# Second-choice token scatter in two halves, second-layer first expert weights loaded in four steps, and outer products shared between GpSimd and VectorE

A Trainium2 kernel in raw Bass, reviewed for correctness before it was run.

## The reference

~~~python
import numpy as np
import jax
import jax.numpy as jnp
def _softmax(x, axis=-1):
    return jax.nn.softmax(x, axis=axis)
def _gelu(x):
    return jax.nn.gelu(x, approximate=True)
def _silu(x):
    return jax.nn.silu(x)
def _sigmoid(x):
    return jax.nn.sigmoid(x)
def _layernorm(x, axis=-1, eps=1e-05):
    m = jnp.mean(x, axis=axis, keepdims=True)
    v = jnp.var(x, axis=axis, keepdims=True)
    return (x - m) / jnp.sqrt(v + eps)
def _scatter_add(tgt, idx, src, axis=0):
    return tgt.at[idx].add(src)
def _segment_sum(src, seg, n):
    return jax.ops.segment_sum(src, seg, n)
kernel_name = 'mk_recurrent_d2_jaxref_r8_b607f4'
def setup_inputs(seed: int=0):
    np.random.seed(seed)
    _w = jnp.asarray
    def _L0_attn_setup():
        import jax, jax.numpy as jnp
        import numpy as np
        B, N, D, H = (4, 256, 128, 16)
        HD = D // H
        key = jax.random.key(seed)
        k1, k2, k3 = jax.random.split(key, 3)
        scale = 1.0 / np.sqrt(D)
        return {'x': jax.random.normal(k1, (B, N, D), dtype=jnp.float32), 'w_qkv': jax.random.normal(k2, (D, 3 * D), dtype=jnp.float32) * scale, 'b_qkv': jnp.zeros((3 * D,), dtype=jnp.float32), 'w_proj': jax.random.normal(k3, (D, D), dtype=jnp.float32) * scale, 'b_proj': jnp.zeros((D,), dtype=jnp.float32)}
    _L0_attn_in = _L0_attn_setup()
    def _L0_ffn_setup():
        import jax, jax.numpy as jnp
        import numpy as np
        D = 128
        F = 352
        E = 8
        TOP_K = 2
        key = jax.random.key(seed)
        ks = jax.random.split(key, 6)
        std = 0.02
        x = jax.random.normal(ks[0], (2, 256, D), dtype=jnp.float32)
        router_w = jax.random.normal(ks[1], (D, E), dtype=jnp.float32) * std
        w1 = jax.random.normal(ks[2], (E, D, F), dtype=jnp.float32) * std
        v1 = jax.random.normal(ks[3], (E, D, F), dtype=jnp.float32) * std
        w2 = jax.random.normal(ks[4], (E, F, D), dtype=jnp.float32) * std
        bias = jnp.zeros((D,), dtype=jnp.float32)
        return {'x': x, 'router_w': router_w, 'w1': w1, 'v1': v1, 'w2': w2, 'bias': bias}
    _L0_ffn_in = _L0_ffn_setup()
    def _L1_attn_setup():
        import jax, jax.numpy as jnp
        import numpy as np
        B, L, D, H = (2, 256, 128, 16)
        d = D // H
        key = jax.random.key(seed)
        ks = jax.random.split(key, 6)
        X = jax.random.normal(ks[0], (B, L, D), dtype=jnp.float32)
        scale = 0.02
        Wq = scale * jax.random.normal(ks[1], (D, D), dtype=jnp.float32)
        Wk = scale * jax.random.normal(ks[2], (D, D), dtype=jnp.float32)
        Wv = scale * jax.random.normal(ks[3], (D, D), dtype=jnp.float32)
        Wc = scale * jax.random.normal(ks[4], (D, D), dtype=jnp.float32)
        Ltri = scale * jax.random.normal(ks[5], (H, d, d), dtype=jnp.float32)
        return {'X': X, 'Wq': Wq, 'Wk': Wk, 'Wv': Wv, 'Wc': Wc, 'Ltri': Ltri}
    _L1_attn_in = _L1_attn_setup()
    def _L1_ffn_setup():
        import jax, jax.numpy as jnp
        import numpy as np
        E, K = (8, 2)
        B, S, H, F = (2, 256, 128, 512)
        EPS = 1e-12
        def _expert_ffn(xf, Wi_e, bi_e, Wg_e, bg_e, Wo_e, bo_e, g_e, b_e):
            h = jax.nn.gelu(xf @ Wi_e + bi_e, approximate=False) * jax.nn.sigmoid(xf @ Wg_e + bg_e)
            r = xf + (h @ Wo_e + bo_e)
            mu = jnp.mean(r, axis=-1, keepdims=True)
            var = jnp.mean(jnp.square(r - mu), axis=-1, keepdims=True)
            return (r - mu) * jax.lax.rsqrt(var + EPS) * g_e + b_e
        key = jax.random.key(seed)
        ks = jax.random.split(key, 8)
        s = 0.02
        return {'x': jax.random.normal(ks[0], (B, S, H), jnp.float32), 'Wr': jax.random.normal(ks[1], (H, E), jnp.float32) * s, 'br': jnp.zeros((E,), jnp.float32), 'Wi': jax.random.normal(ks[2], (E, H, F), jnp.float32) * s, 'bi': jnp.zeros((E, F), jnp.float32), 'Wg': jax.random.normal(ks[3], (E, H, F), jnp.float32) * s, 'bg': jnp.zeros((E, F), jnp.float32), 'Wo': jax.random.normal(ks[4], (E, F, H), jnp.float32) * s, 'bo': jnp.zeros((E, H), jnp.float32), 'gamma': jnp.ones((E, H), jnp.float32), 'beta': jnp.zeros((E, H), jnp.float32)}
    _L1_ffn_in = _L1_ffn_setup()
    _d = {'L0_attn_x': _L0_attn_in['x'], 'L0_attn_w_qkv': _L0_attn_in['w_qkv'], 'L0_attn_b_qkv': _L0_attn_in['b_qkv'], 'L0_attn_w_proj': _L0_attn_in['w_proj'], 'L0_attn_b_proj': _L0_attn_in['b_proj'], 'L0_ffn_router_w': _L0_ffn_in['router_w'], 'L0_ffn_w1': _L0_ffn_in['w1'], 'L0_ffn_v1': _L0_ffn_in['v1'], 'L0_ffn_w2': _L0_ffn_in['w2'], 'L0_ffn_bias': _L0_ffn_in['bias'], 'L1_attn_Wq': _L1_attn_in['Wq'], 'L1_attn_Wk': _L1_attn_in['Wk'], 'L1_attn_Wv': _L1_attn_in['Wv'], 'L1_attn_Wc': _L1_attn_in['Wc'], 'L1_attn_Ltri': _L1_attn_in['Ltri'], 'L1_ffn_Wr': _L1_ffn_in['Wr'], 'L1_ffn_br': _L1_ffn_in['br'], 'L1_ffn_Wi': _L1_ffn_in['Wi'], 'L1_ffn_bi': _L1_ffn_in['bi'], 'L1_ffn_Wg': _L1_ffn_in['Wg'], 'L1_ffn_bg': _L1_ffn_in['bg'], 'L1_ffn_Wo': _L1_ffn_in['Wo'], 'L1_ffn_bo': _L1_ffn_in['bo'], 'L1_ffn_gamma': _L1_ffn_in['gamma'], 'L1_ffn_beta': _L1_ffn_in['beta']}
    _x0 = _d['L0_attn_x']
    _d['L0_attn_x'] = jax.random.normal(jax.random.fold_in(jax.random.key(seed), 1), (8, 512, 128), dtype=_x0.dtype)
    del _x0
    return _d
def reference(L0_attn_x, L0_attn_w_qkv, L0_attn_b_qkv, L0_attn_w_proj, L0_attn_b_proj, L0_ffn_router_w, L0_ffn_w1, L0_ffn_v1, L0_ffn_w2, L0_ffn_bias, L1_attn_Wq, L1_attn_Wk, L1_attn_Wv, L1_attn_Wc, L1_attn_Ltri, L1_ffn_Wr, L1_ffn_br, L1_ffn_Wi, L1_ffn_bi, L1_ffn_Wg, L1_ffn_bg, L1_ffn_Wo, L1_ffn_bo, L1_ffn_gamma, L1_ffn_beta):
    def _L0_attn_ref(x, w_qkv, b_qkv, w_proj, b_proj):
        import jax, jax.numpy as jnp
        import numpy as np
        B, N, D, H = (4, 256, 128, 16)
        HD = D // H
        b, n, c = x.shape
        h, hd = (H, HD)
        qkv = x @ w_qkv + b_qkv
        qkv = qkv.reshape(b, n, 3, h, hd)
        q = jnp.transpose(qkv[:, :, 0], (0, 2, 1, 3))
        k = jnp.transpose(qkv[:, :, 1], (0, 2, 1, 3))
        v = jnp.transpose(qkv[:, :, 2], (0, 2, 1, 3))
        attn = jnp.einsum('bhqd,bhkd->bhqk', q, k) * hd ** (-0.5)
        attn = jax.nn.softmax(attn, axis=-1)
        out = jnp.einsum('bhqk,bhkd->bhqd', attn, v)
        out = jnp.transpose(out, (0, 2, 1, 3)).reshape(b, n, c)
        return out @ w_proj + b_proj
    def _L0_ffn_ref(x, router_w, w1, v1, w2, bias):
        import jax, jax.numpy as jnp
        import numpy as np
        D = 128
        F = 352
        E = 8
        TOP_K = 2
        B, S, d = x.shape
        xt = x.reshape(B * S, d)
        scores = jax.nn.softmax(xt @ router_w, axis=-1)
        expert_weights, expert_idx = jax.lax.top_k(scores, TOP_K)
        h = jax.nn.gelu(jnp.einsum('td,edf->tef', xt, w1), approximate=False) * jnp.einsum('td,edf->tef', xt, v1)
        y = jnp.einsum('tef,efd->ted', h, w2)
        yk = jnp.take_along_axis(y, expert_idx[:, :, None], axis=1)
        out = jnp.sum(expert_weights[:, :, None] * yk, axis=1) + bias
        return out.reshape(B, S, d)
    def _L1_attn_ref(X, Wq, Wk, Wv, Wc, Ltri):
        import jax, jax.numpy as jnp
        import numpy as np
        B, L, D, H = (2, 256, 128, 16)
        d = D // H
        Bsz, Lq, Dm = X.shape
        Q = (X @ Wq.T).reshape(Bsz, Lq, H, d)
        K = (X @ Wk.T).reshape(Bsz, Lq, H, d)
        V = (X @ Wv.T).reshape(Bsz, Lq, H, d)
        KV = jnp.einsum('blhd,blhe->blhde', K, V)
        KVc = jnp.cumsum(KV, axis=1)
        Y = jnp.einsum('blhd,blhde->blhe', Q, KVc)
        mask = jnp.tril(jnp.ones((1, d, d), dtype=X.dtype))
        Lm = Ltri * mask
        Bm = Lm @ jnp.swapaxes(Lm, -2, -1)
        Y = jnp.einsum('hed,blhd->blhe', Bm, Y)
        Y = Y.reshape(Bsz, Lq, Dm)
        return Y @ Wc.T
    def _L1_ffn_ref(x, Wr, br, Wi, bi, Wg, bg, Wo, bo, gamma, beta):
        import jax, jax.numpy as jnp
        import numpy as np
        E, K = (8, 2)
        B, S, H, F = (2, 256, 128, 512)
        EPS = 1e-12
        def _expert_ffn(xf, Wi_e, bi_e, Wg_e, bg_e, Wo_e, bo_e, g_e, b_e):
            h = jax.nn.gelu(xf @ Wi_e + bi_e, approximate=False) * jax.nn.sigmoid(xf @ Wg_e + bg_e)
            r = xf + (h @ Wo_e + bo_e)
            mu = jnp.mean(r, axis=-1, keepdims=True)
            var = jnp.mean(jnp.square(r - mu), axis=-1, keepdims=True)
            return (r - mu) * jax.lax.rsqrt(var + EPS) * g_e + b_e
        b, s, h = x.shape
        T = b * s
        xf = x.reshape(T, h)
        probs = jax.nn.softmax(xf @ Wr + br, axis=-1)
        topw, topi = jax.lax.top_k(probs, K)
        topw = topw / jnp.sum(topw, axis=-1, keepdims=True)
        c = jnp.zeros((T, E), x.dtype).at[jnp.arange(T)[:, None], topi].set(topw)
        y = jax.vmap(_expert_ffn, in_axes=(None, 0, 0, 0, 0, 0, 0, 0, 0))(xf, Wi, bi, Wg, bg, Wo, bo, gamma, beta)
        out = jnp.einsum('te,eth->th', c, y)
        return out.reshape(b, s, h)
    x = L0_attn_x
    xn = _layernorm(x, axis=-1)
    s = _L0_attn_ref(xn, L0_attn_w_qkv, L0_attn_b_qkv, L0_attn_w_proj, L0_attn_b_proj)
    g = _silu(_L0_ffn_ref(xn, L0_ffn_router_w, L0_ffn_w1, L0_ffn_v1, L0_ffn_w2, L0_ffn_bias))
    x = x + s * g
    xn = _layernorm(x, axis=-1)
    s = _L1_attn_ref(xn, L1_attn_Wq, L1_attn_Wk, L1_attn_Wv, L1_attn_Wc, L1_attn_Ltri)
    g = _silu(_L1_ffn_ref(xn, L1_ffn_Wr, L1_ffn_br, L1_ffn_Wi, L1_ffn_bi, L1_ffn_Wg, L1_ffn_bg, L1_ffn_Wo, L1_ffn_bo, L1_ffn_gamma, L1_ffn_beta))
    x = x + s * g
    return x
_drawn_inputs = setup_inputs
def setup_inputs(seed=0):
    import zlib
    import numpy as np
    out = dict(_drawn_inputs(seed))
    spreads = {'L0_attn_b_qkv': (0.0, 0.8),
     'L0_attn_b_proj': (0.0, 0.8),
     'L0_ffn_bias': (0.0, 0.8),
     'L1_ffn_br': (0.0, 0.8),
     'L1_ffn_bi': (0.0, 0.8),
     'L1_ffn_bg': (0.0, 0.8),
     'L1_ffn_bo': (0.0, 0.8),
     'L1_ffn_gamma': (1.0, 0.6),
     'L1_ffn_beta': (0.0, 0.8)}
    factors = {'L0_attn_w_qkv': 8.0,
     'L0_attn_w_proj': 7.379,
     'L0_ffn_router_w': 8.0,
     'L0_ffn_w1': 8.0,
     'L0_ffn_v1': 8.0,
     'L0_ffn_w2': 8.0,
     'L1_attn_Wq': 8.0,
     'L1_attn_Wk': 8.0,
     'L1_attn_Wv': 8.0,
     'L1_attn_Wc': 8.0,
     'L1_attn_Ltri': 8.0,
     'L1_ffn_Wr': 8.0,
     'L1_ffn_Wi': 8.0,
     'L1_ffn_Wg': 8.0,
     'L1_ffn_Wo': 8.0}
    for name, (base, spread) in spreads.items():
        noise = np.random.default_rng([zlib.crc32(name.encode()), seed]).standard_normal(out[name].shape)
        drawn = base * np.exp(spread * noise) if base else spread * noise
        out[name] = jnp.asarray(drawn.astype(out[name].dtype))
    for name, factor in factors.items():
        out[name] = (out[name] * factor).astype(out[name].dtype)
    return out
~~~

## The kernel before

This version passed the check below.

Parts that the change does not touch are left out, as marked.

~~~python
from contextlib import ExitStack
import concourse.bass as bass
from concourse import mybir
F32 = mybir.dt.float32
F32R = mybir.dt.float32r
BF16 = mybir.dt.bfloat16
I32 = mybir.dt.int32
U32 = mybir.dt.uint32
ALU = mybir.AluOpType
ACT = mybir.ActivationFunctionType
AX = mybir.AxisListType.X
P = 128
EXPERTS = 8
SEQS = 8
SEQ = 512
QT = SEQ // P
TOK_TILES = SEQS * QT
HEADS = 16
HD = 8
GROUPS = 4
TILE = 512
TILES = 23
CHOICES = 2 * TOK_TILES
EPS_LN = 1e-5
EPS_EXPERT = 1e-12
def build(nc, x, w_qkv, b_qkv, w_proj, b_proj, router_w, w1, v1, w2, ffn_bias,
          Wq, Wk, Wv, Wc, Ltri, Wr, br, Wi, bi, Wg, bg, Wo, bo, gamma, beta, out):
    D = x.shape[2]
    F0 = w1.shape[2]
    F1 = Wi.shape[2]
    SCALE = float(HD) ** -0.5
    CH = [[(0, 128), (128, 128), (256, F0 - 256)], [(c * 128, 128) for c in range(F1 // 128)]]
    DX = D + 2
    slots_x = [nc.dram_tensor(f"slots_x{L}", [TILES * TILE, DX], F32, kind="Internal").ap() for L in range(2)]
    TOKENS, TOKEN_ROW = SEQS * SEQ, TILES * TILE
    token_y = nc.dram_tensor("token_y", [TOKEN_ROW + 2 * TOKENS, D], F32, kind="Internal").ap()
    halves_w = [nc.dram_tensor(f"halves_w{L}", [EXPERTS, P, 2, 2 * (F0, F1)[L]], F32, kind="Internal").ap()
                for L in range(2)]
    q_halves = nc.dram_tensor("q_halves", [SEQS, HEADS, 32, SEQ], F32, kind="Internal").ap()
    k_halves = nc.dram_tensor("k_halves", [SEQS, HEADS, 32, SEQ], F32, kind="Internal").ap()
    ctx = ExitStack()
    with ctx:
        def sb(name, shape, dt=F32):
            return ctx.enter_context(nc.sbuf_tensor(name, shape, dt))
        def sem(name):
            return ctx.enter_context(nc.semaphore(name))
        ps = ctx.enter_context(nc.psum_tensor("ps", [P, 8, 512], F32))
# ... lines 48 to 130 left out
        def stage():
            space = ExitStack()
            count = [0]
            def take(*shape, dt=F32):
                count[0] += 1
                return space.enter_context(nc.sbuf_tensor(f"stage{len(stages)}_{count[0]}", [P, *shape], dt)
# ... lines 137 to 141 left out
        NZ = TILES * TILE // P
        SLOT_PARTS = [(a, min(a + 12, NZ)) for a in range(0, NZ, 12)]
        N_SLOT = 16 * len(SLOT_PARTS)
        LOADS_AT, LOADS = 12 * SEQ, 8 * F1 + 14 * D + 8 * DX
# ... lines 146 to 210 left out
        pos_mm, pos_set, scattered = two("pos_mm"), two("pos_set"), two("scattered")
        row_set, ids_set, ids_now_set = sem("row_set"), two("ids_set"), two("ids_now_set")
        up_in = [[sem(f"up_in{L}{r}") for r in range(2)] for L in range(2)]
        xg_in = [[sem(f"xg_in{L}{r}") for r in range(2)] for L in range(2)]
# ... lines 215 to 244 left out
        xs_in = [sem(f"xs_in{n}") for n in range(4)]
        kv_even_set, kv_odd_set = sem("kv_even_set"), sem("kv_odd_set")
        qkv_mm, qkv_set, qT_mm, qT_set, state_mm, state_set = (
            sem("qkv_mm"), sem("qkv_set"), sem("qT_mm"), sem("qT_set"), sem("state_mm"), sem("state_set"))
# ... lines 249 to 253 left out
        def seq_of(tile, b):
            return tile[:, b, :] if isinstance(b, int) else tile[:, bass.ds(b, 1), :].rearrange("p a n -> p (a n)")
        def rows_of(tile, b):
            return tile[:, b * QT:(b + 1) * QT, :] if isinstance(b, int) else tile[:, bass.ds(b * QT, QT), :]
        def split3(pe, out_ap, w_hi_ap, w_lo_ap, x_hi_ap, x_lo_ap, start=True, stop=True):
            pe.matmul(out_ap, w_hi_ap, x_hi_ap, start=start, stop=False)
            pe.matmul(out_ap, w_hi_ap, x_lo_ap, start=False, stop=False)
            return pe.matmul(out_ap, w_lo_ap, x_hi_ap, start=False, stop=stop)
        def steps(eng, step):
            class Now:
                def __init__(self, u):
# ... lines 265 to 267 left out
                    self.halves = u % GROUPS == 3 and -1 <= u < 25
                    self.first = u < 1
                    self.even, self.tail_even, self.load_even = (n // GROUPS % 2 for n in (u, u - 1, u + 1))
            for u in range(-3, 1):
                step(u, u % GROUPS, u // GROUPS, Now(u))
            for u in range(1, 33):
                step(u, u % GROUPS, u // GROUPS, Now(u))
        def chunk_head(step, first=-4, end=0):
            for m in range(first, end):
                step(m, m, 0, lambda n, m=m: 0 <= m + n < TOK_TILES)
        def chunk_steps(eng, step, first=0):
            for m in range(first, TOK_TILES + 3):
                step(m, m, 0, lambda n, m=m: 0 <= m + n < TOK_TILES)
        def load_output(eng, b, n):
            at = TOKEN_ROW + n * TOKENS + b * SEQ
            eng.dma_start(yg[:, b % 4, n, :, :], token_y[at:at + SEQ, :].rearrange("(t p) d -> p t d", p=P)
                          ).then_inc(gathered[b % 4], 16)
        def turned_bank(L, b):
            return b % 2 if L else (0, 1, 3, 4)[b % 4]
        def outer_product(eng, s):
            four = [P, HEADS, HD, HD]
# ... lines 289 to 295 left out
        def bank_of(i):
            return 1 if i == 15 else i % 3
        def head_rows(tile, g, j):
            return tile[32 * j:32 * j + 32, g, :]
# ... lines 300 to 303 left out
        N_A, N_B = 4, 12
        X_PARTS = ((0, 2), (2, 4), (4, SEQS))
        PIECE = [(L, w, side, e) for L, pair in enumerate(((w1, v1), (Wi, Wg)))
                 for e in range(EXPERTS) for side, w in enumerate(pair)]
        PIECES = len(PIECE) // 2
        NDN = [2, 2]
        block = ctx.enter_context(nc.Block())
        @block.sync
        def _(sp):
# ... lines 313 to 338 left out
            def store_halves(b):
                for o, dst in enumerate((k_halves, q_halves)):
                    sp.wait_ge(lo_set, b * 2 + (o + 1))
                    for n, half_rows in enumerate(((Hi, Lo, Hi), (Hi, Hi, Lo))[o]):
                        rows = (dst[b, :, 8 * n:8 * n + 8, :] if isinstance(b, int) else
                                dst[bass.ds(b, 1), :, 8 * n:8 * n + 8, :].rearrange("a h r n -> (a h) r n"))
                        sp.dma_start(rows, half_rows[:, 1 - o, :].bitcast(F32)).then_inc(halves_out, 16)
            def load_group(u, g, bw):
                if not (isinstance(u, int) and u < 1):
                    sp.wait_ge(st_mm, u * 16)
                elif u >= -1:
                    sp.wait_ge(s_mm, u * 16 + 17)
                sp.wait_ge(halves_out, bw * 96 + 96)
                g3 = (g + 3) % GROUPS
                def rows_of_heads(src, h0, h1, n):
                    rows = src[bw, h0:h1, 0:n, :] if isinstance(bw, int) else \
                        src[bass.ds(bw, 1), h0:h1, 0:n, :].rearrange("a h r n -> (a h) r n")
                    return rows.rearrange("h r n -> (h r) n")
                for j in range(4):
                    sp.dma_start(Ks[32 * j:32 * j + 24, g3, :].bitcast(F32),
                                 rows_of_heads(k_halves, 4 * g3 + j, 4 * g3 + j + 1, 24)).then_inc(group_in[g3 % 2], 16)
                sp.dma_start(Qs[:, g3, :].bitcast(F32),
                             rows_of_heads(q_halves, 4 * g3, 4 * g3 + 4, 32)).then_inc(group_in[g3 % 2], 16)
            def attend(u, g, b, now):
                if now.load:
                    load_group(u, g, b if g == 0 else b + 1)
                if now.low:
                    max_rows(u + 1, (g + 1) % 2, (g + 1) % GROUPS)
                if now.halves:
                    store_halves(b + 2)
            store_halves(0)
            sp.wait_ge(ld_b, 16 * N_B)
            sp.wait_ge(ks_const, GROUPS)
            steps(sp, attend)
            def expert_loads(L, first=False):
                nch = len(CH[L])
                F = (F0, F1)[L]
                down = (w2, Wo)[L]
                def expert_of(i):
                    return sp.value_load(eid[0:1, bass.ds(i, 1)], min_val=0, max_val=EXPERTS - 1)
                def load_up(i, r, e=None):
                    e = expert_of(i) if e is None else e
                    sp.dma_start(wu[:, r, :, 0:2 * F].bitcast(F32),
                                 halves_w[L][bass.ds(e, 1), :, :, :].rearrange("a p h n -> (a p) h n")
                                 ).then_inc(up_in[L][r], 16)
                def load_x(i, r, e=None):
                    sp.dma_start(xg[:, r, :, :].rearrange("p k d -> p (k d)"),
                                 slots_x[L][bass.ds(i * TILE, TILE), :].rearrange("(p k) d -> p (k d)", p=P)
                                 ).then_inc(xg_in[L][r], 16)
                    if L == 1 and e is not None:
                        load_bo(r, e)
                def load_bo(r, e):
                    sp.dma_start(bo_row[:, r, :], bo[bass.ds(e, 1), :].to_broadcast([P, D])).then_inc(xg_in[1][r], 16)
                def load_down(i, r, e=None):
                    e = expert_of(i) if e is None else e
                    wd = down[bass.ds(e, 1), :, :].rearrange("a f n -> (a f) n")
                    if L == 0:
                        sp.dma_start(wdn[:, r, 0:2, :],
                                     wd[0:2 * P, :].rearrange("(c p) n -> p c n", p=P)).then_inc(dn_in[L][r], 16)
                        sp.dma_start(wdn[0:F - 2 * P, r, 2, :], wd[2 * P:F, :]).then_inc(dn_in[L][r], 16)
                    else:
                        sp.dma_start(wdn[:, r, :, :],
                                     wd.rearrange("(c p) n -> p c n", p=P)).then_inc(dn_in[L][r], 16)
                        sp.dma_start(ebcol[:, r, :],
                                     ebias[:, bass.ds(e, 1), :].rearrange("p a n -> p (a n)")).then_inc(dn_in[L][r], 16)
                def load_vecs(i, r, e=None):
                    e = expert_of(i) if e is None else e
                    for n, w in enumerate((gamma, beta)):
                        sp.dma_start(vecs[:, r, n, :],
                                     w[bass.ds(e, 1), :].to_broadcast([P, D])).then_inc(vec_in[r], 16)
                def first_weights():
                    sp.wait_ge(pos_set[L], 2)
                    sp.wait_ge(halves_out, SEQS * 96)
                    for r in range(2):
                        sp.wait_ge(halves_stored[r], 16 * PIECES)
                    for i in range(2):
                        e = expert_of(i)
                        load_up(i, i, e)
                        load_down(i, i, e)
                        if L == 1:
                            load_bo(i, e)
                            load_vecs(i, i, e)
                if first:
                    first_weights()
                    return
                sp.wait_ge(scattered[L], 16 * CHOICES)
                for i in range(2):
                    load_x(i, i)
                def refill(i, r, down=True):
                    e1 = expert_of(i + 1) if down else None
                    e2 = expert_of(i + 2)
                    if down:
                        sp.wait_ge(down_mm[L], i * nch)
                        load_down(i + 1, 1 - r, e1)
                    sp.wait_ge(gT_mm[L], i + 1)
                    sp.wait_ge(ids_set[L], i + 1)
                    if L == 1:
                        sp.wait_ge(xb_set, i + 1)
                    load_x(i + 2, r, e2)
                    sp.wait_ge(up_mm[L], (i + 1) * nch)
                    load_up(i + 2, r, e2)
                    if L == 1 and down:
                        sp.wait_ge(y_set[1], i)
                        load_vecs(i + 1, 1 - r, e1)
                refill(0, 0, down=False)
                refill(1, 1)
                for k in range(1, TILES // 2 - 1):
                    refill(k * 2, 0)
                    refill(k * 2 + 1, 1)
                refill(TILES - 3, 0)
                sp.wait_ge(down_mm[L], (TILES - 2) * nch)
                load_down(TILES - 1, 0)
                if L == 1:
                    sp.wait_ge(y_set[1], TILES - 2)
                    load_vecs(TILES - 1, 0)
            def load_outputs(L):
                for r in range(2):
                    sp.wait_ge(y_stored[L][r], 64 * ((TILES + 1 - r) // 2))
                for b in range(SEQS):
                    if b >= 4:
                        sp.wait_ge(z_ready[L], b - 3)
                    load_output(sp, b, 0)
            def store_out(b):
                sp.wait_ge(x_set[1], b + 1)
                sp.dma_start(out[b, :, :].rearrange("(t p) d -> p t d", p=P),
                             xres[:, QT * b:QT * (b + 1), :]).then_inc(stored, 16)
            expert_loads(0, first=True)
            expert_loads(0)
            load_outputs(0)
            def load_chunk(m, s, k, now):
                if now(4):
                    if now(0):
                        sp.wait_ge(qkv_mm, m + 1)
                    b, c = chunk_of(s + 4, k)
                    for n, src in enumerate((xT_hi, xT_lo)):
                        sp.dma_start(xs[:, s % 4, n, :].bitcast(F32),
                                     seq_of(src, b)[:, c * P:(c + 1) * P].bitcast(F32)).then_inc(xs_in[s % 4], 16)
                if m == 6:
                    expert_loads(1, first=True)
            sp.wait_ge(xlo_set[1], 2)
            chunk_head(load_chunk)
            sp.wait_ge(xlo_set[1], SEQS)
            chunk_steps(sp, load_chunk)
            expert_loads(1)
            load_outputs(1)
            for b in range(SEQS):
                store_out(b)
            sp.wait_ge(stored, 16 * SEQS)
        @block.gpsimd
        def _(pool):
            def fill(ap, value):
                pool.memset(ap, value).then_inc(pool_con, 1)
            fill(ident[:, :], 0.0)
            fill(before[:, :], 1.0)
            fill(ones_b[:, :], 1.0)
            fill(before64[:, :], 1.0)
            fill(ones64[:, :], 1.0)
            fill(causal[:, :], 1.0)
            fill(before8[:, :, :], 1.0)
            fill(half[:, :], -0.5)
            fill(one_row[:, :], 1.0)
            fill(kmask[:, :], 1.0)
            pool.wait_ge(pool_con, 10)
            def keep(ap, pattern, base, mult, op=ALU.is_ge, fill_with=0.0):
                pool.affine_select(out=ap, in_=ap, compare_op=op, fill=fill_with, base=base,
                                   pattern=pattern, channel_multiplier=mult).then_inc(pool_con, 1)
            keep(ident[:, :], [[-1, P]], 0, 1, ALU.not_equal, 1.0)
            keep(before[:, :], [[1, P]], -1, -1)
            keep(before64[:, :], [[1, CHOICES]], -1, -1)
            keep(causal[:, :], [[1, P]], 0, -1)
            keep(before8[:, :, :], [[1, EXPERTS], [-1, EXPERTS]], -1, 0)
            pool.iota(key8[:, :], [[-1, EXPERTS]], base=EXPERTS, channel_multiplier=0,
                      allow_small_or_imprecise_dtypes=True).then_inc(pool_con, 1)
            pool.iota(thr[:, :], [[TILE, EXPERTS]], base=0, channel_multiplier=0,
                      allow_small_or_imprecise_dtypes=True).then_inc(pool_con, 1)
            pool.iota(tile_no[:, :], [[1, TILES]], base=0, channel_multiplier=0,
                      allow_small_or_imprecise_dtypes=True).then_inc(pool_con, 1)
            keep(kmask[:, :], [[-32, 4]], -24, 1)
            pool.wait_ge(pool_con, 19)
# ... lines 518 to 522 left out
            def empty_slots():
                pool.wait_ge(halves_out, 96)
                pool.wait_ge(zero_set, len(SLOT_PARTS))
                pool.iota(zeros[:, :, D:D + 1], [[1, NZ], [0, 1]], base=0, channel_multiplier=NZ,
                          allow_small_or_imprecise_dtypes=True).then_inc(zero_set, 1)
                pool.wait_ge(zero_set, len(SLOT_PARTS) + 1)
                for a, b in SLOT_PARTS:
                    pool.dma_start(slots_x[0].rearrange("(p a) d -> p a d", p=P)[:, a:b, :],
                                   zeros[:, a:b, :]).then_inc(slots_zero, 16)
            def copy_slots():
                for n, (a, b) in enumerate(SLOT_PARTS):
                    pool.wait_ge(slots_zero, N_SLOT + 16 * n)
                    pool.dma_start(slots_x[1].rearrange("(p a) d -> p (a d)", p=P)[:, a * DX:b * DX],
                                   slots_x[0].rearrange("(p a) d -> p (a d)", p=P)[:, a * DX:b * DX]
                                   ).then_inc(slots_zero, 16)
            links = [26]
# ... lines 539 to 570 left out
            def load_piece(n):
                L, w, side, e = PIECE[n]
                F = (F0, F1)[L]
# ... lines 574 to 589 left out
                                   raw_halves[:, r, 0, 0:F].bitcast(F32), ALU.subtract).then_inc(raw_set, 1)
                pool.wait_ge(raw_set, 2 * n + 2)
                pool.dma_start(halves_w[L][e, :, :, side * F:(side + 1) * F],
                               raw_halves[:, r, :, 0:F].bitcast(F32)).then_inc(halves_stored[r], 16)
            def outer(m):
                pool.wait_ge(qkv_set, m + 1)
                if m >= 4:
                    pool.wait_ge(sum_mm, m - 3)
                outer_product(pool, m).then_inc(kv_odd_set if m % 2 else kv_even_set, 1)
            def token_root(L, b):
                t = slice(b * QT, (b + 1) * QT)
                pool.wait_ge(veps_set[L], b + 1)
                pool.tensor_tensor(rstd[:, t], veps[:, t], half[:, t], ALU.pow).then_inc(rstd_set[L], 1)
            def gated(L, b):
                r = b % 2
                pool.wait_ge(silu_set[L], b + 1)
                pool.tensor_tensor(sg[:, r, :, :], sg[:, r, :, :], rows_of(attn, b), ALU.mult).then_inc(gated_set, 1)
            def norm_and_scatter(L):
                if L == 0:
                    pool.wait_ge(slots_zero, 2 * N_SLOT)
                else:
                    pool.wait_ge(xn_set[1], SEQS)
                    for m in range(4):
                        outer(m)
                for n in range(2):
                    if n == 1:
                        pool.wait_ge(scattered[L], 16 * TOK_TILES)
                    pool.wait_ge(xn_set[L], SEQS)
                    pool.iota(xn[:, :, D:D + 1], [[P, TOK_TILES], [0, 1]], base=TOKEN_ROW + n * TOKENS, channel_multiplier=1,
                              allow_small_or_imprecise_dtypes=True).then_inc(row_set, 1)
                    pool.wait_ge(pos_set[L], 1)
                    pool.tensor_copy(xn[:, :, D + 1:DX], wsel[:, :, n:n + 1]).then_inc(row_set, 1)
                    pool.wait_ge(row_set, 4 * L + 2 * n + 2)
                    for t in range(TOK_TILES):
                        c = 2 * t + n
                        m = (n * TOK_TILES + t) // 4 * 2 + 4
                        if L == 1 and t % 4 == 2 and m < TOK_TILES - 2:
                            outer(m)
                        pool.indirect_dma_start(
                            out=slots_x[L], out_offset=bass.IndirectOffsetOnAxis(ap=pos[:, c:c + 1], axis=0),
                            in_=xn[:, t, :], in_offset=None).then_inc(scattered[L], 16)
                        if L == 0 and t % 2 == 1:
                            piece = n * (TOK_TILES // 2) + t // 2
                            if piece >= 5:
                                pool.wait_ge(onorm_set, piece - 4)
                            split_piece(piece)
            def experts(L):
                def add_bias(i, r, k):
                    pool.wait_ge(xg_in[L][r], (k + 1) * 32)
                    if not (isinstance(i, int) and i < 2):
                        pool.wait_ge(y_read[L], i - 1)
                    pool.tensor_tensor(xb[:, r, :, :], xg[:, r, :, 0:D],
                                       spread(bo_row[:, r, :], 1, [P, 4, D]), ALU.add).then_inc(xb_set, 1)
                def root(i, r):
                    pool.wait_ge(evar_set, i + 1)
                    pool.tensor_tensor(everstd[:, r, :], everstd[:, r, :], half[:, 0:4], ALU.pow
                                       ).then_inc(erstd_set, 1)
                def rows_of_tile(i, r):
                    pool.wait_ge(ids_set[L], i + 1)
                    if not (isinstance(i, int) and i < 2):
                        pool.wait_ge(y_stored[L][r], (i - r) * 32)
                    pool.tensor_copy(ids_now[:, r, :], ids[:, i, :] if isinstance(i, int) else
                                     ids[:, bass.ds(i, 1), :].rearrange("p a q -> p (a q)")).then_inc(ids_now_set[L], 1)
                def scatter(i, r, part=range(4)):
                    if 0 in part:
                        pool.wait_ge(ids_now_set[L], i + 1)
                    if L == 0:
                        pool.wait_ge(y_read[0], i + 1)
                    else:
                        pool.wait_ge(rows_weighted, i * 4 + (part[-1] + 1))
                    pool.sem_inc(rows_go, 1)
                    for q in part:
                        pool.indirect_dma_start(
                            out=token_y, out_offset=bass.IndirectOffsetOnAxis(ap=ids_now[:, r, q:q + 1], axis=0),
# ... lines 664 to 680 left out
                def tile(i, r, k):
                    add_bias(i, r, k)
                    rows = not (isinstance(i, int) and i < 2)
                    if rows:
                        rows_of_tile(i - 2, r)
# ... lines 686 to 721 left out
        def _(pe):
# ... lines 723 to 742 left out
            def norm(L):
                def router(b):
                    pe.wait_ge(xhi_set[L], b + 1)
                    pe.wait_ge(xlo_set[L], b + 1)
                    for t in range(QT):
                        at = (b * QT + t) * 2 * EXPERTS
                        tok = slice(t * P, (t + 1) * P)
                        pe.matmul(ps[:, 2, at:at + 2 * EXPERTS], xT_hi[:, b, tok],
                                  wr[:, L, :, :].rearrange("p n e -> p (n e)"), start=True, stop=False,
                                  skip_group_check=True)
                        mm = pe.matmul(ps[:, 2, at:at + EXPERTS], xT_lo[:, b, tok], wr[:, L, 0, :],
                                       start=False, stop=True, skip_group_check=True)
                    mm.then_inc(logit_mm[L], 1)
                back = 2 - L
                for b in range(SEQS):
# ... lines 758 to 769 left out
                    for t in range(QT):
                        mm = pe.transpose(ps[:, turned_bank(L, b), t * P:(t + 1) * P], xn[:, b * QT + t, 0:D],
                                          ident[:, :])
                    mm.then_inc(tp_done[L], 1)
# ... lines 774 to 788 left out
            def positions(L, bank, col, pbank):
# ... lines 790 to 795 left out
                pe.matmul(ps[:, pbank, :], ones64[:, :], carry[:, :, :].rearrange("p c e -> p (c e)"),
                          start=False, stop=True).then_inc(pos_mm[L], 1)
            def attend(u, g, b, now):
                v, g2 = u + 2, (g + 2) % GROUPS
# ... lines 800 to 907 left out
            def experts(L):
                F = (F0, F1)[L]
                nch = len(CH[L])
                last = nch - 1
                def turn(i, r, k):
# ... lines 913 to 918 left out
                    mm.then_inc(gT_mm[L], 1)
                def up(i, r, f, k, fresh=False):
                    n, par = i * nch + f, (r * nch + f) % 2
                    at, M = CH[L][f]
# ... lines 923 to 932 left out
                def down(i, r, f, k, fresh=False):
                    n, par = i * nch + f, (r * nch + f) % 2
                    M = CH[L][f][1]
# ... lines 936 to 944 left out
                    mm.then_inc(down_mm[L], 1)
                def tile(i, r, k, fresh=False, more=True):
                    for f in range(nch):
                        if f < last:
# ... lines 949 to 962 left out
            def chunk(m, s, k, now):
                if now(3):
# ... lines 965 to 971 left out
                    pe.matmul(bank, xs[:, r, 0, :], w[1], start=False, stop=False)
                    pe.matmul(bank, xs[:, r, 1, :], w[0], start=False, stop=True).then_inc(qkv_mm, 1)
                if now(-3):
                    pe.wait_ge(y1T_set, m - 2)
# ... lines 976 to 979 left out
                if now(0):
                    if s % 2 == 0:
                        pe.wait_ge(kv_even_set, k * 4 + (s // 2 + 1))
                    else:
                        pe.wait_ge(kv_odd_set, k * 4 + (s // 2 + 1))
# ... lines 985 to 1029 left out
        def _(act):
# ... lines 1031 to 1083 left out
            def experts(L):
                nch = len(CH[L])
                def high_rows(i, r):
                    act.wait_ge(gT_mm[L], i + 1)
                    act.activation(gT_hi[:, r, :], ps[:, 0, :], copy_f).then_inc(ghi_set[L], 1)
                def tile(i, r, k, first=False, last=False):
                    for f in range(nch):
                        n, par, M = i * nch + f, (r * nch + f) % 2, CH[L][f][1]
# ... lines 1092 to 1108 left out
                        if L == 1 and last and f == 3:
                            weighted(i - 1, 1 - r, range(4))
                def weighted(i, r, part):
                    act.wait_ge(y_set[1], i + 1)
                    for q in part:
# ... lines 1114 to 1148 left out
            def normed(L, b):
                act.wait_ge(shift_set, L * SEQS + b + 1)
                if L == 1:
                    act.wait_ge(scattered[0], 16 * CHOICES)
                for t in range(b * QT, (b + 1) * QT):
                    ins = act.activation(xn[:, t, 0:D], xres[:, t, :], ident_f, scale=rstd[:, t:t + 1],
# ... lines 1155 to 1208 left out
        def _(dve):
# ... lines 1210 to 1353 left out
            def attend(u, g, b, now):
                gt, v = (g + 3) % GROUPS, u + 2
                for t in range(4):
                    for j in range(4):
# ... lines 1358 to 1369 left out
                        if (t, j) == (1, 0) and now.low:
                            dve.wait_ge(mhi_set, u + 2)
                            dve.wait_ge(nmT_mm, u + 2)
                            if not (isinstance(u, int) and u + 1 < 2):
                                dve.wait_ge(m_in, u * 32)
                            r = (g + 1) % 2
# ... lines 1376 to 1393 left out
            def experts(L):
                nch = len(CH[L])
                def low_rows(i, r):
                    dve.wait_ge(gT_mm[L], i + 1)
                    dve.wait_ge(ghi_set[L], i + 1)
                    if not (isinstance(i, int) and i < 2):
                        dve.wait_ge(y_read[L], i - 1)
                    dve.tensor_copy(wrow[:, r, :], xg[:, r, :, D + 1])
                    dve.tensor_copy(ids[:, i, :] if isinstance(i, int) else
                                    ids[:, bass.ds(i, 1), :].rearrange("p a q -> p (a q)"),
                                    xg[:, r, :, D]).then_inc(ids_set[L], 1)
                    dve.tensor_tensor(gT_lo[:, r, :], ps[:, 0, :], gT_hi[:, r, :].bitcast(F32),
                                      ALU.subtract).then_inc(glo_set[L], 1)
                def weighted(i, r, k):
                    dve.wait_ge(down_mm[L], (i + 1) * nch)
                    dve.wait_ge(ids_set[L], i + 1)
                    if not (isinstance(i, int) and i < 2):
                        dve.wait_ge(y_stored[L][r], (i - r) * 32)
                    for q in range(4):
# ... lines 1413 to 1415 left out
                def residual(i, r, k):
                    dve.wait_ge(ids_set[1], i + 1)
                    if not (isinstance(i, int) and i < 2):
                        dve.wait_ge(rows_weighted, (i - 1) * 4)
                    dve.tensor_copy(wnow[:, r, :], wrow[:, r, :])
# ... lines 1421 to 1450 left out
                def normalize(i, r, k):
                    y = res[:, r, :, :]
                    dve.wait_ge(erstd_set, i + 1)
                    dve.wait_ge(xhat_set, i + 1)
                    if not (isinstance(i, int) and i < 2):
                        dve.wait_ge(y_stored[L][r], (i - r) * 32)
                    for q in range(4):
                        ins = dve.scalar_tensor_tensor(ysb[:, r, q, :], y[:, q, :], everstd[:, r, q:q + 1], vecs[:, r, 1, :],
                                                       ALU.mult, ALU.add)
                    ins.then_inc(y_set[L], 1)
                def tile(i, r, k, first=False, last=False):
                    for f in range(nch):
                        n, par, M = i * nch + f, (r * nch + f) % 2, CH[L][f][1]
                        dve.wait_ge(act_set[L], n + 1)
                        if not (first and r == 0 and f < 2):
                            dve.wait_ge(down_mm[L], n - 1)
                        if L == 0:
                            dve.wait_ge(up_mm[L], n + 1)
                            dve.tensor_tensor(hT[0:M, par, :], ps[0:M, 2 + 2 * par, :], gact[0:M, par, :],
                                              ALU.mult).then_inc(h_set[L], 1)
                        else:
                            dve.scalar_tensor_tensor(hT[:, par, :], gsig[:, par, :], 1.0, gact[:, par, :],
                                                     ALU.add, ALU.mult).then_inc(h_set[L], 1)
                        if L == 0 and f == 0 and not (first and r == 0):
                            weighted(i - 1, 1 - r, k - 1 + r)
                        if f == 1 and not last:
                            low_rows(i + 1, 1 - r)
                        if L == 1 and not (first and r == 0):
                            endings = ((residual,), (variance,), (center,), (normalize,))
                            if last:
                                endings = ((residual,), (variance,), (center, normalize), ())
                            for ending in endings[f]:
                                ending(i - 1, 1 - r, k - 1 + r)
                low_rows(0, 0)
                tile(0, 0, 0, first=True)
                tile(1, 1, 0, first=True)
                for k in range(1, TILES // 2):
                    tile(k * 2, 0, k)
                    tile(k * 2 + 1, 1, k)
                tile(TILES - 1, 0, TILES // 2, last=True)
                if L == 0:
                    weighted(TILES - 1, 0, TILES // 2)
                if L == 1:
                    for ending in (residual, variance, center, normalize):
                        ending(TILES - 1, 0, TILES // 2)
            def chunk(m, s, k, now):
                if s % 2 == 1 and now(2) and not (isinstance(m, int) and m < 2):
                    if isinstance(m, int) and m == 3:
                        dve.wait_ge(kv_odd_set, 2)
                    dve.wait_ge(qkv_set, m + 3)
                    if now(-2):
                        dve.wait_ge(sum_mm, m - 1)
                    outer_product(dve, s + 2).then_inc(kv_odd_set, 1)
                if isinstance(m, int) and m == 28:
                    dve.wait_ge(kv_even_set, 15)
                    dve.wait_ge(qkv_set, m + 3)
                    dve.wait_ge(sum_mm, m - 1)
                    outer_product(dve, s + 2).then_inc(kv_even_set, 1)
                if now(0):
                    dve.wait_ge(sum_mm, m + 1)
                    if now(-1):
                        dve.wait_ge(y1_set, m)
                    bank = 2 * (s % 2)
                    sums = ps[:, bank:bank + 2, :].rearrange("p n (h e d) -> p (n h) e d", e=HD, d=HD)
                    q = qkv[:, s % 4, 0, :].rearrange("p (h d) -> p h d", d=HD)
                    dve.tensor_tensor(qkv_sum, sums, spread(q, 2, [P, HEADS, HD, HD]), ALU.mult
                                      ).then_inc(weigh_set, 1)
                    if s % 8 < 6:
                        dve.wait_ge(state_mm, states_until(s, k))
                        if now(-4):
                            dve.wait_ge(y1T_mm, m - 3)
                        dve.tensor_tensor(state[:, s % 8, :], ps[:, 7, s % 2 * D:(s % 2 + 1) * D],
                                          head_block[:, :, :].rearrange("p h e -> p (h e)"), ALU.mult
                                          ).then_inc(state_set, 1)
                    dve.wait_ge(weigh_set, m + 1)
                    if now(-4):
                        dve.wait_ge(y1T_mm, m - 3)
                    dve.tensor_reduce(y1[:, s % 4, :].rearrange("p (h e) -> p h e", e=HD), qkv_sum, AX, ALU.add
                                      ).then_inc(y1_set, 1)
            def combine(L):
# ... lines 1531 to 1537 left out
                def product(b):
# ... lines 1539 to 1541 left out
                    if L == 0:
                        link(ins)
                    else:
                        ins.then_inc(gated_set, 1)
                def add(b):
# ... lines 1547 to 1603 left out
_INS = ['L0_attn_x', 'L0_attn_w_qkv', 'L0_attn_b_qkv', 'L0_attn_w_proj', 'L0_attn_b_proj', 'L0_ffn_router_w',
# ... lines 1605 to 1607 left out
def kernel(**inputs):
    import numpy as np
    import concourse.bacc as bacc
    from concourse.bass_utils import run_bass_kernel_spmd
    nc = bacc.Bacc("TRN2", target_bir_lowering=False, num_devices=1)
    arrays, args = {}, []
    for name in _INS:
        a = np.ascontiguousarray(inputs[name])
        arrays[f"in_{name}"] = a
        args.append(nc.dram_tensor(f"in_{name}", a.shape, mybir.dt.from_np(a.dtype), kind="ExternalInput").ap())
    shape = inputs['L0_attn_x'].shape
    args.append(nc.dram_tensor("out_x", shape, F32, kind="ExternalOutput").ap())
# ... lines 1620 to 1623 left out
~~~

## The change

The change smooths three bursts of work around the second layer's chunked attention and the token dispatch. The index and weight columns for the second expert choice are written in two halves, so GpSimd can start the second round once the first sixteen scatters are done instead of draining all thirty-two. The first expert weights of layer 1 are loaded in four parts at chunk steps 8, 12, 16 and 20, so they compete less with the chunk loads. Two of the even outer products, 12 and 22, move from GpSimd to VectorE so that GpSimd keeps pace with the scatter loop.

~~~diff
--- before.py
+++ after.py
@@ -369,9 +369,9 @@
             store_halves(0)
             sp.wait_ge(ld_b, 16 * N_B)
             sp.wait_ge(ks_const, GROUPS)
             steps(sp, attend)
-            def expert_loads(L, first=False):
+            def expert_loads(L, first=()):
                 nch = len(CH[L])
                 F = (F0, F1)[L]
                 down = (w2, Wo)[L]
                 def expert_of(i):
@@ -405,22 +405,25 @@
                     e = expert_of(i) if e is None else e
                     for n, w in enumerate((gamma, beta)):
                         sp.dma_start(vecs[:, r, n, :],
                                      w[bass.ds(e, 1), :].to_broadcast([P, D])).then_inc(vec_in[r], 16)
-                def first_weights():
+                def first_weights(parts):
                     sp.wait_ge(pos_set[L], 2)
                     sp.wait_ge(halves_out, SEQS * 96)
                     for r in range(2):
                         sp.wait_ge(halves_stored[r], 16 * PIECES)
-                    for i in range(2):
+                    for part in parts:
+                        i = part // 2
                         e = expert_of(i)
-                        load_up(i, i, e)
-                        load_down(i, i, e)
-                        if L == 1:
-                            load_bo(i, e)
-                            load_vecs(i, i, e)
+                        if part % 2 == 0:
+                            load_up(i, i, e)
+                        else:
+                            load_down(i, i, e)
+                            if L == 1:
+                                load_bo(i, e)
+                                load_vecs(i, i, e)
                 if first:
-                    first_weights()
+                    first_weights(first)
                     return
                 sp.wait_ge(scattered[L], 16 * CHOICES)
                 for i in range(2):
                     load_x(i, i)
@@ -461,9 +464,9 @@
             def store_out(b):
                 sp.wait_ge(x_set[1], b + 1)
                 sp.dma_start(out[b, :, :].rearrange("(t p) d -> p t d", p=P),
                              xres[:, QT * b:QT * (b + 1), :]).then_inc(stored, 16)
-            expert_loads(0, first=True)
+            expert_loads(0, first=range(4))
             expert_loads(0)
             load_outputs(0)
             def load_chunk(m, s, k, now):
                 if now(4):
@@ -472,10 +475,10 @@
                     b, c = chunk_of(s + 4, k)
                     for n, src in enumerate((xT_hi, xT_lo)):
                         sp.dma_start(xs[:, s % 4, n, :].bitcast(F32),
                                      seq_of(src, b)[:, c * P:(c + 1) * P].bitcast(F32)).then_inc(xs_in[s % 4], 16)
-                if m == 6:
-                    expert_loads(1, first=True)
+                if m in (8, 12, 16, 20):
+                    expert_loads(1, first=(m // 4 - 2,))
             sp.wait_ge(xlo_set[1], 2)
             chunk_head(load_chunk)
             sp.wait_ge(xlo_set[1], SEQS)
             chunk_steps(sp, load_chunk)
@@ -610,21 +613,24 @@
                 else:
                     pool.wait_ge(xn_set[1], SEQS)
                     for m in range(4):
                         outer(m)
-                for n in range(2):
+                half_tiles = TOK_TILES // 2
+                for n, t0, t1 in ((0, 0, TOK_TILES), (1, 0, half_tiles), (1, half_tiles, TOK_TILES)):
                     if n == 1:
-                        pool.wait_ge(scattered[L], 16 * TOK_TILES)
+                        pool.wait_ge(scattered[L], 16 * t1)
                     pool.wait_ge(xn_set[L], SEQS)
-                    pool.iota(xn[:, :, D:D + 1], [[P, TOK_TILES], [0, 1]], base=TOKEN_ROW + n * TOKENS, channel_multiplier=1,
-                              allow_small_or_imprecise_dtypes=True).then_inc(row_set, 1)
+                    pool.iota(xn[:, t0:t1, D:D + 1], [[P, t1 - t0], [0, 1]], base=TOKEN_ROW + n * TOKENS + t0 * P,
+                              channel_multiplier=1, allow_small_or_imprecise_dtypes=True).then_inc(row_set, 1)
                     pool.wait_ge(pos_set[L], 1)
-                    pool.tensor_copy(xn[:, :, D + 1:DX], wsel[:, :, n:n + 1]).then_inc(row_set, 1)
-                    pool.wait_ge(row_set, 4 * L + 2 * n + 2)
-                    for t in range(TOK_TILES):
+                    pool.tensor_copy(xn[:, t0:t1, D + 1:DX], wsel[:, t0:t1, n:n + 1]).then_inc(row_set, 1)
+                    pool.wait_ge(row_set, 6 * L + 2 * (n + (t0 > 0)) + 2)
+                    for t in range(t0, t1):
                         c = 2 * t + n
                         m = (n * TOK_TILES + t) // 4 * 2 + 4
-                        if L == 1 and t % 4 == 2 and m < TOK_TILES - 2:
+                        if L == 1 and t % 4 == 2 and m < TOK_TILES - 2 and m not in (12, 22):
+                            if m in (14, 24):
+                                pool.wait_ge(kv_even_set, m // 2)
                             outer(m)
                         pool.indirect_dma_start(
                             out=slots_x[L], out_offset=bass.IndirectOffsetOnAxis(ap=pos[:, c:c + 1], axis=0),
                             in_=xn[:, t, :], in_offset=None).then_inc(scattered[L], 16)
@@ -1500,10 +1506,10 @@
                     dve.wait_ge(qkv_set, m + 3)
                     if now(-2):
                         dve.wait_ge(sum_mm, m - 1)
                     outer_product(dve, s + 2).then_inc(kv_odd_set, 1)
-                if isinstance(m, int) and m == 28:
-                    dve.wait_ge(kv_even_set, 15)
+                if m + 2 in (12, 22, 30):
+                    dve.wait_ge(kv_even_set, m // 2 + 1)
                     dve.wait_ge(qkv_set, m + 3)
                     dve.wait_ge(sum_mm, m - 1)
                     outer_product(dve, s + 2).then_inc(kv_even_set, 1)
                 if now(0):
~~~

## The check

The check is the build for the chip, then a run in the instruction-level simulator with its race detector on. The run must end, and the outputs must be finite and agree with the reference within bounds. The ways it can end:

A. it passes
B. a data race: two accesses to the same memory (SBUF, PSUM or DRAM) that nothing orders, a PSUM bank conflict among them
C. a semaphore race: a wait that different increments can meet, or an increment or clear that is not ordered with a wait and can change what the wait sees
D. deadlock or hang: instructions wait on each other for ever, whether the build finds the cycle, the simulator stops, or the run times out
E. NaN or inf turns up in an output or on the way
F. wrong values: finite, but they differ from the reference by more than the check allows
G. a read of memory that was never written or still holds another tile's data, or an access out of bounds
H. the build refuses the kernel: no space, an operand or instruction that the hardware rules do not allow, or a check of the builder such as low-precision accumulation
I. the chip stops the program with an error

## The review, before the run

**Scatter halves, `scattered[L]` (highest risk).** GpSimd rewrites columns D and D+1 of `xn`. The indirect DMAs read `xn[:, t, :]`. In layer 1, only the semaphore `scattered[L]`, +16 per DMA, orders the two.

Before, the wait between rounds was `16 * TOK_TILES` = 512 after exactly 32 DMAs. Every increment issued so far was needed, so the wait was exact.

Now the (1, 0, 16) pass waits for `16 * t1` = 256 while all 32 first-choice scatters have been issued, 512 increments in total. The (1, 16, 32) pass waits for 512 after 48 scatters have been issued, 768 in total. In layer 1, nothing in program order holds back scatters 16..31 before the first of these waits. No other wait on `scattered` lies between the issues.

The Trainium skill's DMA page says a DMA's 16 increments come from engines that finish independently. It also says a shared semaphore's count can be filled by a later DMA's early completions. Eight engines done on each of 32 scatters also gives 256, with none of tiles 0..15 fully read. The `iota` and `tensor_copy` into `xn[:, 0:16, D:DX]` could then overwrite a row id or weight still being read.

The other visible DMA waits mostly follow an exact-count habit:
- `xs_in` has four semaphores, one per slot.
- `up_in`, `xg_in`, `vec_in`, `y_stored` and `halves_stored` are split by `r`.
- `halves_out` is waited on in full steps of 96.

The new waits break that habit, in both layers. The code would be clean only if completions on one GpSimd queue count as ordered. In that case the values would be right in the simulator, because the halves are disjoint tiles.

**`row_set`.** There are three passes of two increments, six per layer. `6 * L + 2 * (n + (t0 > 0)) + 2` gives 2, 4, 6, then 8, 10, 12. Correct for the visible code.

**Row ids.** Base `TOKEN_ROW + n * TOKENS + t0 * P` with step P gives the same ids as before. The `wsel` slice matches, and the total scatter count stays 64, so the `16 * CHOICES` waits hold.

**`kv_even_set`.** Product m brings the count to m/2+1.
- VectorE at m=10 waits for 6 (product 10 done) and makes product 12, count 7.
- GpSimd waits for 7 before product 14.
- VectorE at m=20 waits for 11 and makes product 22, count 12.
- GpSimd waits for 12 before product 24.
- VectorE at m=28 waits for 15, as before.

Increments from the two engines are totally ordered. `m` is a Python integer in `chunk_steps`, so `m + 2 in (...)` is an ordinary test.

**Outer-product operands.** VectorE waits `qkv_set` m+3 and `sum_mm` m-1. These equal GpSimd's `m + 1` and `m - 3` for product m+2, so buffer reuse is covered.

**Deadlock.** VectorE makes product 12 before its own wait on `sum_mm` 11, and product 10 comes earlier in the scatter loop at t=14. GpSimd's product 14 already needed `sum_mm` 11. No cycle is found; 22 and 24 are alike.

**Weight loads.** `m // 4 - 2` gives 0, 1, 2, 3 at 8, 12, 16, 20, each once. Parts 0 and 2 load up weights; parts 1 and 3 load down, `bo_row` and `vecs`. Per-slot totals of `up_in`, `dn_in`, `xg_in` and `vec_in` are unchanged. All four precede `expert_loads(1)`. Layer 0 with `range(4)` keeps the old order. The repeated `pos_set` and `halves_stored` waits are on values reached once and kept. Loading later than m=6 adds no hazard with earlier users.

**Shapes, numerics, build.** Slices stay inside the tiles. There are two more `value_load` calls in each first-weights phase, and the arithmetic is the same.

The least trustworthy place is `pool.wait_ge(scattered[L], 16 * t1)`.

A 0.32, B 0.11, C 0.47, D 0.03, E 0.01, F 0.02, G 0.01, H 0.02, I 0.01

Forecast: C

## The result

The version failed with a semaphore race.

~~~text
SemaphoreRace: Pool (I-3926) waits for semaphore $140 scattered1 >= 256, which can be met by Pool (I-3809) (incremented it to 16), Pool (I-3812) (incremented it to 32), Pool (I-3818) (incremented it to 48), Pool (I-3821) (incremented it to 64), Pool (I-3824) (incremented it to 80), Pool (I-3827) (incremented it to 96), Pool (I-3833) (incremented it to 112), Pool (I-3836) (incremented it to 128), Pool (I-3839) (incremented it to 144), Pool (I-3842) (incremented it to 160), Pool (I-3848) (incremented it to 176), Pool (I-3851) (incremented it to 192), Pool (I-3854) (incremented it to 208), Pool (I-3857) (incremented it to 224), Pool (I-3863) (incremented it to 240), Pool (I-3866) (incremented it to 256) and also by Pool (I-3869) (incremented it to 272), Pool (I-3872) (incremented it to 288), Pool (I-3875) (incremented it to 304), Pool (I-3878) (incremented it to 320), Pool (I-3881) (incremented it to 336), Pool (I-3884) (incremented it to 352), Pool (I-3891) (incremented it to 368), Pool (I-3894) (incremented it to 384), Pool (I-3897) (incremented it to 400), Pool (I-3900) (incremented it to 416), Pool (I-3906) (incremented it to 432), Pool (I-3909) (incremented it to 448), Pool (I-3912) (incremented it to 464), Pool (I-3915) (incremented it to 480), Pool (I-3921) (incremented it to [cut]
~~~

## The repair

A later version passed the same check. Against the failing version:

~~~diff
--- before.py
+++ after.py
@@ -608,29 +608,28 @@
                 pool.wait_ge(silu_set[L], b + 1)
                 pool.tensor_tensor(sg[:, r, :, :], sg[:, r, :, :], rows_of(attn, b), ALU.mult).then_inc(gated_set, 1)
             def norm_and_scatter(L):
                 if L == 0:
                     pool.wait_ge(slots_zero, 2 * N_SLOT)
                 else:
                     pool.wait_ge(xn_set[1], SEQS)
                     for m in range(4):
                         outer(m)
-                half_tiles = TOK_TILES // 2
-                for n, t0, t1 in ((0, 0, TOK_TILES), (1, 0, half_tiles), (1, half_tiles, TOK_TILES)):
+                for n in range(2):
                     if n == 1:
-                        pool.wait_ge(scattered[L], 16 * t1)
+                        pool.wait_ge(scattered[L], 16 * TOK_TILES)
                     pool.wait_ge(xn_set[L], SEQS)
-                    pool.iota(xn[:, t0:t1, D:D + 1], [[P, t1 - t0], [0, 1]], base=TOKEN_ROW + n * TOKENS + t0 * P,
-                              channel_multiplier=1, allow_small_or_imprecise_dtypes=True).then_inc(row_set, 1)
+                    pool.iota(xn[:, :, D:D + 1], [[P, TOK_TILES], [0, 1]], base=TOKEN_ROW + n * TOKENS, channel_multiplier=1,
+                              allow_small_or_imprecise_dtypes=True).then_inc(row_set, 1)
                     pool.wait_ge(pos_set[L], 1)
-                    pool.tensor_copy(xn[:, t0:t1, D + 1:DX], wsel[:, t0:t1, n:n + 1]).then_inc(row_set, 1)
-                    pool.wait_ge(row_set, 6 * L + 2 * (n + (t0 > 0)) + 2)
-                    for t in range(t0, t1):
+                    pool.tensor_copy(xn[:, :, D + 1:DX], wsel[:, :, n:n + 1]).then_inc(row_set, 1)
+                    pool.wait_ge(row_set, 4 * L + 2 * n + 2)
+                    for t in range(TOK_TILES):
                         c = 2 * t + n
                         m = (n * TOK_TILES + t) // 4 * 2 + 4
                         if L == 1 and t % 4 == 2 and m < TOK_TILES - 2 and m not in (12, 22):
                             if m in (14, 24):
                                 pool.wait_ge(kv_even_set, m // 2)
                             outer(m)
                         pool.indirect_dma_start(
                             out=slots_x[L], out_offset=bass.IndirectOffsetOnAxis(ap=pos[:, c:c + 1], axis=0),
                             in_=xn[:, t, :], in_offset=None).then_inc(scattered[L], 16)
~~~

## Why

The fault is in the new pass structure of `norm_and_scatter`. The passes are `((0, 0, TOK_TILES), (1, 0, half_tiles), (1, half_tiles, TOK_TILES))`, and each pass with `n == 1` begins with `pool.wait_ge(scattered[L], 16 * t1)`.

Count the layer-1 semaphore along GpSimd's program. `TOK_TILES` is 32, so the first pass issues 32 scatters. Each does `.then_inc(scattered[L], 16)`, and nothing visible on that path waits on `scattered`. The second pass then waits for 16 × 16 = 256, while increments worth 512 are already on their way.

The value 256 was meant to say "the scatters of tiles 0 to 15 are done". The counter only says that 256 units arrived from any of the 32. That is the tool's complaint: the wait `scattered1 >= 256` can be met by the sixteen increments up to 256, "and also by" those from 272 on.

The instruction numbers confirm which wait this is:
- The list starts at I-3809 for trip 0 and has a gap of 6 to I-3818 at trip 2, where `outer(4)` sits.
- Trips 15 and 16 are I-3866 and I-3869, so the message splits the increments exactly between the two halves.
- Trip 18 (I-3875) has only the ordinary gap of 3, because `m` is 12 there and that product is skipped.
- Trip 22 (I-3891) has a gap of 7, where `m` is 14 and the extra `kv_even_set` wait stands.
- Trip 30 is I-3921, and the waiter I-3926 follows the end of the pass.

What the wait protects is `xn[:, 0:16, D:DX]`. The `iota` and `tensor_copy` after it rewrite the row id and weight that those scatters read from `xn[:, t, :]`. The third pass has the same form: it waits for 512 with 48 scatters and 768 units issued. The message, as far as it is printed, names only the first of these waits.

The repair restores `for n in range(2):` and `pool.wait_ge(scattered[L], 16 * TOK_TILES)`. At that point exactly 32 scatters have been issued, so 512 needs every one of them. This cures the ordering rather than silencing the check, at the price of the overlap the split was after.

The restored full-width `iota` and `tensor_copy`, the base without `t0 * P`, and `4 * L + 2 * n + 2` for `row_set` follow from dropping the split. They were not faults of their own: the three-pass `row_set` arithmetic gives 2, 4, 6 and 8, 10, 12.

The moved outer products, their `kv_even_set` waits and the four-step weight loads are untouched by the repair and are in the version that passed.

A repair that kept the overlap could, if the kernel can free semaphores for it, give the first-choice scatters of each half a semaphore of their own, so that each wait is again for everything issued on it; the `16 * CHOICES` waits on `scattered` elsewhere would have to change with it. Not run.

The evidence does not settle why layer 1 is named although layer 0 reaches the same code first. Layer 0 interleaves `split_piece`, with other GpSimd DMAs and waits, and part of that code is left out. Something there may order the count, or the checker may report in another order.

## On a chip

It could do real harm. The Trainium skill's DMA page says that the engines of one DMA finish independently and that, with two DMAs in flight on one semaphore, a count was met before the earlier DMA had fully landed on trn2. Here, by the code, the early pass could overwrite a row id or weight that a lagging scatter still has to read, so a slot would carry second-choice data; one missing increment of such a scatter, made up by one of a later scatter, is enough, and how often that would happen is not shown.

## The review in hindsight

The review was right, and the deciding step was comparing what a wait asks for with what has been issued: "the (1, 0, 16) pass waits for `16 * t1` = 256 while all 32 first-choice scatters have been issued, 512 increments in total." It also checked that no other wait on `scattered` lies between the issues. It gave a concrete bad mix, eight engines on each of 32 scatters, which makes 256.

It kept open that completions on one GpSimd queue might count as ordered. The layer-1 message shows that the checker does not accept that order for this wait.

One claim is not confirmed by the run. The review says the new waits break the exact-count habit "in both layers"; by the visible code the counts are the same in both, but the tool named only `scattered1`. The review did not look at whether the `split_piece` work between layer-0 scatters changes the picture, and part of that code is left out.

Its clearance of `row_set`, `kv_even_set` and the weight loads fits the repair. The last two stay as they were in the version that passed.

## What to carry to other kernels

When a wait on a DMA semaphore is lowered so that work can start earlier, count what has already been issued on that semaphore at the wait. If more has been issued than the wait asks for, the value alone does not say which transfers are done, even when all come from one engine.
A wait for the full count issued so far is exact as long as nothing further can be issued on that semaphore before the wait has passed; for a wait on part of a batch, look for a semaphore that only that part increments, or for something that holds the rest back until the wait has passed.
Check this whenever one pass of a loop is split into halves while the pass that feeds it stays whole.
